# A change to a kernel

A Trainium2 kernel in raw Bass. Each change is traced through the code before it is run; then its result is given, and at the end why.

## The inputs

From the reference program:

~~~python
kernel_name = 'mk_decoder_preln_d1_seqx_r8_ec0aa5'
~~~

The reference program's inputs, by name, type and shape:

~~~text
x: float32 [2, 256, 256]
ctx_2048: float32 [2, 512, 256]
mask_BxS2_bk0: bool [2, 512]
L0_attn_Wq: float32 [256, 256]
L0_attn_bq: float32 [256]
L0_attn_Wk: float32 [256, 256]
L0_attn_bk: float32 [256]
L0_attn_Wv: float32 [256, 256]
L0_attn_bv: float32 [256]
L0_attn_Wo: float32 [256, 256]
L0_attn_bo: float32 [256]
L0_ffn_router_weight: float32 [16, 256]
L0_ffn_router_bias: float32 [16]
L0_ffn_gate_up_proj: float32 [16, 256, 512]
L0_ffn_gate_up_proj_bias: float32 [16, 512]
L0_ffn_down_proj: float32 [16, 256, 256]
L0_ffn_down_proj_bias: float32 [16, 256]
~~~

## The kernel

This version passes the check below.

~~~python
from contextlib import ExitStack
import concourse.bass as bass
from concourse import mybir
F32 = mybir.dt.float32
F32R = mybir.dt.float32r
BF16 = mybir.dt.bfloat16
U8 = mybir.dt.uint8
ALU = mybir.AluOpType
ACT = mybir.ActivationFunctionType
AX = mybir.AxisListType
P = 128
B, S, D = 2, 256, 256
M = 512
H, DH = 16, 16
E, F = 16, 256
TOP_K = 4
T = B * S
NC = T // P
QC = S // P
KD = D // P
KM = M // P
HG = 4
NG = H // HG
G8 = P // DH
HP = 32
EPS = 1e-5
ALPHA, LIMIT = 1.702, 7.0
NEG = -1e30
GU = 2 * F * KD
DW = D * KD
def decoder_layer(nc, x_d, ctx_d, ctxT_d, wqkv_d, wo_d, params_d, rows_d, mask_d, dbias_d, we_d, out_d):
    ctx = ExitStack()
    with ctx:
        def sb(name, shape, dt=F32):
            return ctx.enter_context(nc.sbuf_tensor(name, shape, dt))
        def sem(name):
            return ctx.enter_context(nc.semaphore(name))
        PS = ctx.enter_context(nc.psum_tensor("PS", [P, 8, 512], F32))
        x = sb("x", [P, NC, D])
        ctx_sb = sb("ctx_sb", [P, B * KM, D])
        ctxT = sb("ctxT", [P, B * KD, M])
        wqkv = sb("wqkv", [P, 3, KD, D])
        wo = sb("wo", [P, KD, D])
        params = sb("params", [P, 4 + 4 * E + KD * E])
        rows = sb("rows", [P, 2 * D + E])
        mask8 = sb("mask8", [1, B * M], U8)
        dbias = sb("dbias", [E, D])
        raw_g = [sb(f"raw_g{i}", [P, GU]) for i in range(2)]
        raw_w = [sb(f"raw_w{i}", [P, DW]) for i in range(2)]
        bq, bk = params[:, 0:2], params[:, 2:4]
        gub = params[:, 4:4 + 4 * E].rearrange("p (e g m) -> p e g m", e=E, g=2)
        routerT = params[:, 4 + 4 * E:].rearrange("p (k e) -> p k e", k=KD)
        bv_b, bo_b, rb_b = rows[:, 0:D], rows[:, D:2 * D], rows[:, 2 * D:]
        ident = sb("ident", [P, P])
        ident_bf = sb("ident_bf", [P, P], BF16)
        causal = sb("causal", [P, P], BF16)
        headmask = sb("headmask", [P, G8])
        ones_bf = sb("ones_bf", [1, P], BF16)
        warm = sb("warm", [P, 512], BF16)
        half = sb("half", [P, NC])
        ones_f = sb("ones_f", [P, E])
        one1 = sb("one1", [1, P])
        xb = sb("xb", [P, NC, D])
        xn = sb("xn", [P, NC, D])
        xT = sb("xT", [P, KD, T])
        qT = sb("qT", [P, KD, T])
        kT = sb("kT", [P, KD, T])
        kblk = sb("kblk", [P, B * KD, G8, S])
        vp = sb("vp", [P, NC, H, HP])
        pr0 = sb("pr0", [P, HG, P])
        pr1 = sb("pr1", [P, HG, S])
        pt0 = sb("pt0", [P, HG, P])
        pt1 = sb("pt1", [P, QC, HG, P])
        nmax = sb("nmax", [P, 2, HG])
        osum = sb("osum", [P, NG, T])
        rsum = sb("rsum", [P, QC, H])
        att = sb("att", [P, NC, D])
        attT = sb("attT", [P, KD, T])
        x2 = sb("x2", [P, NC, D])
        x3 = sb("x3", [P, NC, D])
        stats = sb("stats", [P, NC, 6])
        mv = sb("mv", [P, NC, 2])
        ve = sb("ve", [P, NC])
        rstd = sb("rstd", [P, NC])
        maskf = sb("maskf", [1, B * M])
        pen = sb("pen", [1, B * M], BF16)
        valid1 = sb("valid1", [1, B])
        valid = sb("valid", [P, B])
        xmax = sb("xmax", [P, NC])
        xbias = sb("xbias", [P, NC])
        xsum = sb("xsum", [P, NC])
        xrec = sb("xrec", [P, NC])
        xrv = sb("xrv", [P, NC])
        xp = [pr1[:, 0:2, :].rearrange("p a b -> p (a b)"), pr1[:, 2:4, :].rearrange("p a b -> p (a b)")]
        xpt = [pt1[:, 0], pt1[:, 1]]
        logits = sb("logits", [P, NC, E])
        top8 = sb("top8", [P, NC, 8])
        gt = sb("gt", [P, NC, E])
        eq = sb("eq", [P, NC, E])
        rank = sb("rank", [P, NC, E])
        need = sb("need", [P, NC])
        cnt = sb("cnt", [P, NC])
        within = sb("within", [P, NC, E])
        sel_eq = sb("sel_eq", [P, NC, E])
        sel = sb("sel", [P, NC, E])
        dlog = sb("dlog", [P, NC, E])
        elog = sb("elog", [P, NC, E])
        esel = sb("esel", [P, NC, E])
        etot = sb("etot", [P, NC])
        erec = sb("erec", [P, NC])
        score = sb("score", [P, NC, E])
        scoreT = sb("scoreT", [E, T])
        XH = sb("XH", [P, KD, T], F32R)
        XL = sb("XL", [P, KD, T], F32R)
        WHg = [sb(f"WHg{i}", [P, KD, 2, F], F32R) for i in range(2)]
        WLg = [sb(f"WLg{i}", [P, KD, 2, F], F32R) for i in range(2)]
        WHd = [sb(f"WHd{i}", [P, KD, D], F32R) for i in range(2)]
        WLd = [sb(f"WLd{i}", [P, KD, D], F32R) for i in range(2)]
        HH = [sb(f"HH{i}", [P, KD, T], F32R) for i in range(2)]
        HL = [sb(f"HL{i}", [P, KD, T], F32R) for i in range(2)]
        bup1 = sb("bup1", [P, E, 2])
        gcl, sig, glu, upc, hid = (kblk[:, i // 2, 4 * (i % 2):4 * (i % 2) + 4, :].rearrange("p (m h) s -> p m (h s)", m=2)
                                   for i in range(5))
        acc = x3
        x_in, qkv_in, param_in, row_in, ctx_in, ctxT_in, wo_in, mask_in, dbias_in = (
            sem(n) for n in ("x_in", "qkv_in", "param_in", "row_in", "ctx_in", "ctxT_in", "wo_in", "mask_in", "dbias_in"))
        raw_g_in = [sem(f"raw_g_in{i}") for i in range(2)]
        raw_w_in = [sem(f"raw_w_in{i}") for i in range(2)]
        const_step, const_done, ident_done, warm_done = (sem(n) for n in ("const_step", "const_done", "ident_done", "warm_done"))
        dve_step = sem("dve_step")
        bn_done, stat_done, rstd_done, xn_done = sem("bn_done"), sem("stat_done"), sem("rstd_done"), sem("xn_done")
        lnT_done, xT0_done, xT1_done = sem("lnT_done"), sem("xT0_done"), sem("xT1_done")
        q_ps, k_ps, v_ps = sem("q_ps"), sem("k_ps"), sem("v_ps")
        q_done, k_done, v_done = sem("q_done"), sem("k_done"), sem("v_done")
        kblk_dve, kblk_pool = sem("kblk_dve"), sem("kblk_pool")
        sc_done, max_done, exp_done, pT_done = sem("sc_done"), sem("max_done"), sem("exp_done"), sem("pT_done")
        pt0_done, pt1_done, av_done, o_done = sem("pt0_done"), sem("pt1_done"), sem("av_done"), sem("o_done")
        back_done, att_done, attT0_done, attT1_done, proj_done = (
            sem(n) for n in ("back_done", "att_done", "attT0_done", "attT1_done", "proj_done"))
        pen_done, valid_ps, valid_done = sem("pen_done"), sem("valid_ps"), sem("valid_done")
        xs_done, xbias_done, xexp_done, xpT_done = sem("xs_done"), sem("xbias_done"), sem("xexp_done"), sem("xpT_done")
        xpt_done, xav_done, x3_done = sem("xpt_done"), sem("xav_done"), sem("x3_done")
        xh_done, xl_done = sem("xh_done"), sem("xl_done")
        logit_ps, dlog_done, elog_done, score_done = sem("logit_ps"), sem("dlog_done"), sem("elog_done"), sem("score_done")
        scoreT_ps, scoreT_done, dbias_ps = sem("scoreT_ps"), sem("scoreT_done"), sem("dbias_ps")
        whg_done, wlg_done, whd_done, wld_done = sem("whg_done"), sem("wlg_done"), sem("whd_done"), sem("wld_done")
        gu_done, gcl_done, upc_done, sig_done, glu_done = (
            sem(n) for n in ("gu_done", "gcl_done", "upc_done", "sig_done", "glu_done"))
        hid_done, hh_done, hl_done, y_done, acc_done = (
            sem(n) for n in ("hid_done", "hh_done", "hl_done", "y_done", "acc_done"))
        out_done = sem("out_done")
        block = ctx.enter_context(nc.Block())
        def wait(eng, s, value):
            if not isinstance(value, int) or value > 0:
                eng.wait_ge(s, value)
        def all_experts(eng, body):
            for e in (0, 1):
                body(e, e, 0)
            with eng.Fori(1, E // 2 - 1) as pair:
                for slot in (0, 1):
                    body(pair * 2 + slot, slot, pair)
            for e in (E - 2, E - 1):
                body(e, e % 2, e // 2)
        xv = x_d.rearrange("b (c p) d -> p (b c) d", p=P)
        ov = out_d.rearrange("b (c p) d -> p (b c) d", p=P)
        @block.sync
        def _(sp):
            sp.dma_start(x[:, :, :], xv).then_inc(x_in, 16)
            sp.dma_start(wqkv[:, :, :, :], wqkv_d).then_inc(qkv_in, 16)
            for e in range(2):
                sp.dma_start(raw_g[e][:, :], we_d[e, :, 0:GU]).then_inc(raw_g_in[e], 16)
                sp.dma_start(raw_w[e][:, :], we_d[e, :, GU:]).then_inc(raw_w_in[e], 16)
            sp.dma_start(wo[:, :, :], wo_d).then_inc(wo_in, 16)
            sp.dma_start(ctxT[:, :, :], ctxT_d).then_inc(ctxT_in, 16)
            sp.dma_start(ctx_sb[:, :, :], ctx_d.rearrange("b (c p) d -> p (b c) d", p=P)).then_inc(ctx_in, 16)
            with sp.Fori(1, E // 2) as pair:
                for slot in (0, 1):
                    sp.wait_ge(wlg_done, pair * 2 + slot - 1)
                    expert = we_d[bass.ts(pair * 2 + slot, 1)].rearrange("e p n -> p (e n)")
                    sp.dma_start(raw_g[slot][:, :], expert[:, 0:GU]).then_inc(raw_g_in[slot], 16)
                    sp.wait_ge(wld_done, pair * 2 + slot - 1)
                    sp.dma_start(raw_w[slot][:, :], expert[:, GU:]).then_inc(raw_w_in[slot], 16)
            for c in range(NC):
                sp.wait_ge(acc_done, NC * (E + 1) - NC + c + 1)
                sp.dma_start(ov[:, c, :], acc[:, c, :]).then_inc(out_done, 16)
            sp.wait_ge(out_done, 16 * NC)
        @block.gpsimd
        def _(pool):
            step = [0]
            def link(ins):
                step[0] += 1
                ins.then_inc(const_step, 1)
                pool.wait_ge(const_step, step[0])
            g = nc.gpsimd
            g.memset(warm[:, :], 0.0).then_inc(warm_done, 1)
            g.memset(half[:, :], -0.5)
            link(g.memset(ident[:, :], 0.0))
            g.affine_select(out=ident[:, :], in_=ident[:, :], compare_op=ALU.not_equal, fill=1.0, base=0,
                            pattern=[[-1, P]], channel_multiplier=1).then_inc(ident_done, 1)
            link(g.memset(causal[:, :], 0.0))
            link(g.affine_select(out=causal[:, :], in_=causal[:, :], compare_op=ALU.is_ge, fill=NEG, base=0,
                                 pattern=[[-1, P]], channel_multiplier=1))
            pool.wait_ge(ident_done, 1)
            g.tensor_copy(ident_bf[:, :], ident[:, :])
            link(g.memset(headmask[:, :], 1.0))
            link(g.affine_select(out=headmask[:, :], in_=headmask[:, :], compare_op=ALU.is_ge, fill=0.0, base=0,
                                 pattern=[[-DH, G8]], channel_multiplier=1))
            link(g.affine_select(out=headmask[:, :], in_=headmask[:, :], compare_op=ALU.is_ge, fill=0.0, base=DH - 1,
                                 pattern=[[DH, G8]], channel_multiplier=-1))
            g.memset(ones_bf[:, :], 1.0)
            g.memset(ones_f[:, :], 1.0)
            g.memset(one1[:, :], 1.0)
            g.memset(vp[:, :, :, DH:HP], 1.0)
            def rstds(n):
                pool.wait_ge(stat_done, n + 1)
                g.tensor_tensor(rstd[:, :], ve[:, :], half[:, :], ALU.pow).then_inc(rstd_done, 1)
            rstds(0)
            pool.wait_ge(row_in, 16)
            pool.wait_ge(x_in, 16)
            for c in range(NC):
                i = g.tensor_tensor(xb[:, c, :], x[:, c, :], bo_b, ALU.add)
            i.then_inc(const_done, 1)
            for k in range(KD):
                pool.wait_ge(k_done, k + 1)
                for h in range(G8):
                    i = g.tensor_scalar(kblk[:, KD + k, h, :], kT[:, k, S:T], headmask[:, h:h + 1], None, ALU.mult)
                i.then_inc(kblk_pool, 1)
            def low_gate_up(e, slot):
                wait(pool, whg_done, e + 1)
                wait(pool, gu_done, (e - 1) * 4)
                g.tensor_tensor(WLg[slot][:, :, :, :].rearrange("p k g f -> p (k g f)"), raw_g[slot][:, :],
                                WHg[slot][:, :, :, :].rearrange("p k g f -> p (k g f)").bitcast(F32), ALU.subtract
                                ).then_inc(wlg_done, 1)
            def low_down(e, slot):
                wait(pool, whd_done, e + 1)
                wait(pool, y_done, (e - 1) * 2)
                g.tensor_tensor(WLd[slot][:, :, :].rearrange("p k d -> p (k d)"), raw_w[slot][:, :],
                                WHd[slot][:, :, :].rearrange("p k d -> p (k d)").bitcast(F32), ALU.subtract
                                ).then_inc(wld_done, 1)
            low_gate_up(0, 0)
            low_down(0, 0)
            low_gate_up(1, 1)
            rstds(1)
            rstds(2)
            def expert(e, slot, pair):
                for m in range(2):
                    pool.wait_ge(sig_done, e * 2 + (m + 1))
                    wait(pool, hid_done, e * 2 + (m - 1))
                    g.tensor_tensor(glu[:, m, :], gcl[:, m, :], sig[:, m, :], ALU.mult).then_inc(glu_done, 1)
                if not isinstance(e, int) or e + 2 < E:
                    low_gate_up(e + 2, slot)
                if not isinstance(e, int) or e + 1 < E:
                    low_down(e + 1, 1 - slot)
            all_experts(pool, expert)
        @block.scalar
        def _(act):
            a = nc.scalar
            act.dma_start(rows[:, :], rows_d.rearrange("(a n) -> a n", a=1).to_broadcast([P, 2 * D + E])).then_inc(row_in, 16)
            act.dma_start(params[:, :], params_d).then_inc(param_in, 16)
            act.dma_start(mask8[:, :], mask_d.rearrange("(a n) -> a n", a=1)).then_inc(mask_in, 16)
            act.dma_start(dbias[:, :], dbias_d).then_inc(dbias_in, 16)
            a.preload_act_table_set("natural_log_exp_and_others")
            act.wait_ge(lnT_done, 2)
            a.activation(xT[:, :, S:T], PS[:, 1, :].rearrange("p (k n) -> p k n", k=KD), ACT.Copy).then_inc(xT1_done, 1)
            def exps(v):
                u, qc = divmod(v, 2)
                if v >= 2:
                    act.wait_ge(pT_done, v - 1)
                for h in range(HG):
                    if h % 2 == 0:
                        act.wait_ge(max_done, 3 * u + 1 + qc * (1 + h // 2))
                    if qc == 0:
                        i = a.activation(pr0[:, h, :], PS[:, 0, h * P:(h + 1) * P], ACT.Exp, bias=nmax[:, 0, h:h + 1])
                    else:
                        i = a.activation(pr1[:, h, :], PS[:, 1 + h // 2, (h % 2) * S:(h % 2 + 1) * S], ACT.Exp,
                                         bias=nmax[:, 1, h:h + 1])
                i.then_inc(exp_done, 1)
            NV = 2 * B * NG
            for v in range(NV + 2):
                if v < NV:
                    exps(v)
                if 1 <= v <= NV and (v - 1) % 2 == 1:
                    w = v - 1
                    act.wait_ge(pT_done, w + 1)
                    if w >= 2:
                        act.wait_ge(av_done, w - 1)
                    a.activation(pt1[:, :, :, :].rearrange("p c h q -> p (c h q)"),
                                 PS[:, 4:6, :].rearrange("p b n -> p (b n)"), ACT.Copy).then_inc(pt1_done, 1)
                if v >= 2 and (v - 2) % 2 == 1:
                    u = (v - 2) // 2
                    b, hg = divmod(u, NG)
                    act.wait_ge(av_done, 2 * u + 2)
                    a.activation(osum[:, hg, b * S:(b + 1) * S], PS[:, 6 + u % 2, 0:S], ACT.Copy).then_inc(o_done, 1)
            def high_gate_up(e, slot, pair):
                act.wait_ge(raw_g_in[slot], pair * 16 + 16)
                wait(act, gu_done, (e - 1) * 4)
                a.activation(WHg[slot][:, :, :, :].rearrange("p k g f -> p (k g f)"), raw_g[slot][:, :], ACT.Copy
                             ).then_inc(whg_done, 1)
            def high_down(e, slot, pair):
                act.wait_ge(raw_w_in[slot], pair * 16 + 16)
                wait(act, y_done, (e - 1) * 2)
                a.activation(WHd[slot][:, :, :].rearrange("p k d -> p (k d)"), raw_w[slot][:, :], ACT.Copy
                             ).then_inc(whd_done, 1)
            act.wait_ge(lnT_done, 4)
            a.activation(attT[:, :, S:T], PS[:, 1, :].rearrange("p (k n) -> p k n", k=KD), ACT.Copy).then_inc(attT1_done, 1)
            high_gate_up(0, 0, 0)
            high_down(0, 0, 0)
            high_gate_up(1, 1, 0)
            act.wait_ge(lnT_done, 6)
            a.activation(xT[:, :, S:T], PS[:, 3, :].rearrange("p (k n) -> p k n", k=KD), ACT.Copy).then_inc(xT1_done, 1)
            for c in range(NC + 1):
                if c < NC:
                    act.wait_ge(xbias_done, c + 1)
                    if c >= 2:
                        act.wait_ge(xpT_done, c - 1)
                    a.activation(xp[c % 2], PS[:, 4 + c % 2, :], ACT.Exp, bias=xbias[:, c:c + 1], scale=D ** -0.5,
                                 accum_out=xsum[:, c:c + 1]).then_inc(xexp_done, 1)
                if c >= 1:
                    w = c - 1
                    act.wait_ge(xpT_done, w + 1)
                    if w >= 2:
                        act.wait_ge(xav_done, w - 1)
                    a.activation(xpt[w % 2].rearrange("p h q -> p (h q)"), PS[:, 6 + w % 2, :], ACT.Copy
                                 ).then_inc(xpt_done, 1)
            act.wait_ge(lnT_done, 8)
            a.activation(xT[:, :, S:T], PS[:, 3, :].rearrange("p (k n) -> p k n", k=KD), ACT.Copy).then_inc(xT1_done, 1)
            for j in range(2):
                act.wait_ge((xT0_done, xT1_done)[j], 3)
                a.activation(XH[:, :, j * S:(j + 1) * S], xT[:, :, j * S:(j + 1) * S], ACT.Copy).then_inc(xh_done, 1)
            act.wait_ge(dlog_done, 1)
            a.activation(elog[:, :, :], dlog[:, :, :], ACT.Exp).then_inc(elog_done, 1)
            def expert(e, slot, pair):
                for m in range(2):
                    act.wait_ge(gcl_done, e * 2 + (m + 1))
                    wait(act, glu_done, e * 2 + (m - 1))
                    a.activation(sig[:, m, :], gcl[:, m, :], ACT.Sigmoid, scale=ALPHA).then_inc(sig_done, 1)
                def high(m):
                    act.wait_ge(hid_done, e * 2 + (m + 1))
                    wait(act, y_done, (e - 1) * 2)
                    a.activation(HH[slot][:, m, :], hid[:, m, :], ACT.Copy).then_inc(hh_done, 1)
                high(0)
                if not isinstance(e, int) or e + 2 < E:
                    high_gate_up(e + 2, slot, pair + 1)
                high(1)
                if not isinstance(e, int) or e + 1 < E:
                    high_down(e + 1, 1 - slot, pair + slot)
            all_experts(act, expert)
        @block.vector
        def _(dve):
            v_ = nc.vector
            step = [0]
            def link(ins):
                step[0] += 1
                ins.then_inc(dve_step, 1)
                dve.wait_ge(dve_step, step[0])
            def row_stats(src, c):
                v_.bn_stats(stats[:, c, :], src[:, c, :]).then_inc(bn_done, 1)
            def normalise(src, n):
                dve.wait_ge(bn_done, (n + 1) * NC)
                for c in range(NC):
                    i = v_.bn_aggr(mv[:, c, :], stats[:, c, :])
                link(i)
                v_.tensor_scalar(ve[:, :], mv[:, :, 1], EPS, None, ALU.add).then_inc(stat_done, 1)
                dve.wait_ge(rstd_done, n + 1)
                for c in range(NC):
                    v_.tensor_scalar(xn[:, c, :], src[:, c, :], mv[:, c, 0:1], rstd[:, c:c + 1], ALU.subtract, ALU.mult
                                     ).then_inc(xn_done, 1)
            dve.wait_ge(x_in, 16)
            for c in range(NC):
                row_stats(x, c)
            normalise(x, 0)
            dve.wait_ge(lnT_done, 1)
            v_.tensor_copy(xT[:, :, 0:S], PS[:, 0, :].rearrange("p (k n) -> p k n", k=KD)).then_inc(xT0_done, 1)
            dve.wait_ge(param_in, 16)
            v_.tensor_scalar(bup1[:, :, :], gub[:, :, 1, :], 1.0, None, ALU.add)
            dve.wait_ge(mask_in, 16)
            link(v_.tensor_copy(maskf[:, :], mask8[:, :]))
            v_.tensor_scalar(pen[:, :], maskf[:, :], -1.0, -NEG, ALU.add, ALU.mult).then_inc(pen_done, 1)
            v_.tensor_reduce(valid1[:, :], maskf[:, :].rearrange("p (b m) -> p b m", b=B), AX.X, ALU.max).then_inc(pen_done, 1)
            for m in range(KD):
                dve.wait_ge(q_ps, m + 1)
                v_.tensor_scalar(qT[:, m, :], PS[:, 2 + m, :], bq[:, m:m + 1], DH ** -0.25, ALU.add, ALU.mult
                                 ).then_inc(q_done, 1)
            for m in range(KD):
                dve.wait_ge(k_ps, m + 1)
                v_.tensor_scalar(kT[:, m, :], PS[:, 4 + m, :], bk[:, m:m + 1], DH ** -0.25, ALU.add, ALU.mult
                                 ).then_inc(k_done, 1)
            for k in range(KD):
                dve.wait_ge(k_done, k + 1)
                dve.wait_ge(const_done, 1)
                for h in range(G8):
                    i = v_.tensor_scalar(kblk[:, k, h, :], kT[:, k, 0:S], headmask[:, h:h + 1], None, ALU.mult)
                i.then_inc(kblk_dve, 1)
            dve.wait_ge(row_in, 16)
            for c in range(NC):
                dve.wait_ge(v_ps, c // 2 * 2 + 2)
                v_.tensor_tensor(vp[:, c, :, 0:DH], PS[:, 6 + c // 2, (c % 2) * D:(c % 2 + 1) * D].rearrange("p (h d) -> p h d", d=DH),
                                 bv_b.rearrange("p (h d) -> p h d", d=DH), ALU.add).then_inc(v_done, 1)
            NV = 2 * B * NG
            for v in range(NV + 3):
                if v < NV:
                    u = v // 2
                    if v >= 2:
                        dve.wait_ge(exp_done, v - 1)
                    if v % 2 == 0:
                        dve.wait_ge(sc_done, 3 * u + 1)
                        v_.tensor_reduce(nmax[:, 0, :], PS[:, 0, :].rearrange("p (h k) -> p h k", h=HG), AX.X, ALU.max,
                                         negate=True).then_inc(max_done, 1)
                    else:
                        for j in range(2):
                            dve.wait_ge(sc_done, 3 * u + 2 + j)
                            v_.tensor_reduce(nmax[:, 1, 2 * j:2 * j + 2], PS[:, 1 + j, :].rearrange("p (h k) -> p h k", h=2),
                                             AX.X, ALU.max, negate=True).then_inc(max_done, 1)
                if 1 <= v <= NV and (v - 1) % 2 == 0:
                    w = v - 1
                    dve.wait_ge(pT_done, w + 1)
                    if w >= 2:
                        dve.wait_ge(av_done, w - 1)
                    v_.tensor_copy(pt0[:, :, :].rearrange("p h q -> p (h q)"), PS[:, 3, :]).then_inc(pt0_done, 1)
                if v >= 4 and (v - 4) % (2 * NG) == 2 * NG - 2:
                    b = (v - 4) // (2 * NG)
                    dve.wait_ge(back_done, b + 1)
                    heads = PS[:, 4:6, :].rearrange("p c (h i) -> p c h i", i=HP)
                    link(v_.reciprocal(rsum[:, :, :], heads[:, :, :, DH]))
                    for qc in range(QC):
                        v_.tensor_tensor(att[:, b * QC + qc, :].rearrange("p (h i) -> p h i", i=DH), heads[:, qc, :, 0:DH],
                                         rsum[:, qc, :].unsqueeze(2).to_broadcast([P, H, DH]), ALU.mult).then_inc(att_done, 1)
            dve.wait_ge(lnT_done, 3)
            v_.tensor_copy(attT[:, :, 0:S], PS[:, 0, :].rearrange("p (k n) -> p k n", k=KD)).then_inc(attT0_done, 1)
            dve.wait_ge(const_done, 1)
            for c in range(NC):
                dve.wait_ge(proj_done, c + 1)
                link(v_.tensor_tensor(x2[:, c, :], PS[:, (4, 5, 2, 3)[c], 0:D], xb[:, c, :], ALU.add))
                row_stats(x2, c)
            normalise(x2, 1)
            dve.wait_ge(lnT_done, 5)
            v_.tensor_copy(xT[:, :, 0:S], PS[:, 2, :].rearrange("p (k n) -> p k n", k=KD)).then_inc(xT0_done, 1)
            dve.wait_ge(valid_ps, 1)
            v_.tensor_copy(valid[:, :], PS[:, 0, 0:B]).then_inc(valid_done, 1)
            dve.wait_ge(valid_done, 1)
            for c in range(NC + 2):
                if c < NC:
                    dve.wait_ge(xs_done, c + 1)
                    link(v_.tensor_reduce(xmax[:, c:c + 1], PS[:, 4 + c % 2, :], AX.X, ALU.max))
                    v_.tensor_scalar(xbias[:, c:c + 1], xmax[:, c:c + 1], -(D ** -0.5), None, ALU.mult
                                     ).then_inc(xbias_done, 1)
                if c >= 2:
                    w = c - 2
                    dve.wait_ge(xexp_done, w + 1)
                    link(v_.reciprocal(xrec[:, w:w + 1], xsum[:, w:w + 1]))
                    link(v_.tensor_tensor(xrv[:, w:w + 1], xrec[:, w:w + 1], valid[:, w // QC:w // QC + 1], ALU.mult))
                    dve.wait_ge(xav_done, w + 1)
                    v_.scalar_tensor_tensor(out=x3[:, w, :], in0=PS[:, w % 2, 0:D], scalar=xrv[:, w:w + 1],
                                            in1=x2[:, w, :], op0=ALU.mult, op1=ALU.add).then_inc(x3_done, 1)
                    dve.wait_ge(x3_done, w + 1)
                    row_stats(x3, w)
            normalise(x3, 2)
            dve.wait_ge(lnT_done, 7)
            v_.tensor_copy(xT[:, :, 0:S], PS[:, 2, :].rearrange("p (k n) -> p k n", k=KD)).then_inc(xT0_done, 1)
            for j in range(2):
                dve.wait_ge(xh_done, j + 1)
                half_ = slice(j * S, (j + 1) * S)
                v_.tensor_tensor(XL[:, :, half_], xT[:, :, half_], XH[:, :, half_].bitcast(F32), ALU.subtract).then_inc(xl_done, 1)
            dve.wait_ge(logit_ps, 1)
            link(v_.tensor_tensor(logits[:, :, :], PS[:, 4, 0:NC * E].rearrange("p (c e) -> p c e", e=E),
                                  rb_b.unsqueeze(1).to_broadcast([P, NC, E]), ALU.add))
            for c in range(NC):
                i = v_.max(top8[:, c, :], logits[:, c, :])
            link(i)
            kth = top8[:, :, TOP_K - 1:TOP_K].to_broadcast([P, NC, E])
            v_.tensor_tensor(dlog[:, :, :], logits[:, :, :], top8[:, :, 0:1].to_broadcast([P, NC, E]), ALU.subtract
                             ).then_inc(dlog_done, 1)
            v_.tensor_tensor(gt[:, :, :], logits[:, :, :], kth, ALU.is_gt)
            link(v_.tensor_tensor(eq[:, :, :], logits[:, :, :], kth, ALU.is_equal))
            link(v_.tensor_reduce(cnt[:, :], gt[:, :, :], AX.X, ALU.add))
            v_.tensor_scalar(need[:, :], cnt[:, :], -1.0, float(TOP_K), ALU.mult, ALU.add)
            for c in range(NC):
                i = v_.tensor_tensor_scan(rank[:, c, :], ones_f[:, :], eq[:, c, :], 0.0, ALU.mult, ALU.add)
            link(i)
            link(v_.tensor_tensor(within[:, :, :], rank[:, :, :], need[:, :].unsqueeze(2).to_broadcast([P, NC, E]), ALU.is_le))
            link(v_.tensor_tensor(sel_eq[:, :, :], eq[:, :, :], within[:, :, :], ALU.mult))
            link(v_.tensor_tensor(sel[:, :, :], sel_eq[:, :, :], gt[:, :, :], ALU.add))
            dve.wait_ge(elog_done, 1)
            link(v_.tensor_tensor(esel[:, :, :], elog[:, :, :], sel[:, :, :], ALU.mult))
            link(v_.tensor_reduce(etot[:, :], esel[:, :, :], AX.X, ALU.add))
            link(v_.reciprocal(erec[:, :], etot[:, :]))
            v_.tensor_tensor(score[:, :, :], esel[:, :, :], erec[:, :].unsqueeze(2).to_broadcast([P, NC, E]), ALU.mult
                             ).then_inc(score_done, 1)
            dve.wait_ge(scoreT_ps, 1)
            v_.tensor_copy(scoreT[:, :], PS[0:E, 5, :]).then_inc(scoreT_done, 1)
            def weighted_sum(e, slot, chunks):
                for c in chunks:
                    if c % 2 == 0:
                        dve.wait_ge(y_done, e * 2 + (c // 2 + 1))
                    dve.wait_ge(acc_done, e * NC + (c + 1))
                    v_.scalar_tensor_tensor(out=acc[:, c, :], in0=PS[:, 4 + 2 * slot + c // 2, (c % 2) * D:(c % 2 + 1) * D],
                                            scalar=score[:, c, bass.ds(e, 1)], in1=acc[:, c, :], op0=ALU.mult, op1=ALU.add
                                            ).then_inc(acc_done, 1)
            def expert(e, slot, pair):
                def clamp_gate(m):
                    dve.wait_ge(gu_done, e * 4 + (2 * m + 1))
                    wait(dve, glu_done, e * 2 + (m - 1))
                    v_.tensor_scalar(gcl[:, m, :], PS[:, 2 * m, :], gub[:, bass.ds(e, 1), 0, m], LIMIT, ALU.add, ALU.min
                                     ).then_inc(gcl_done, 1)
                def clamp_up(m):
                    dve.wait_ge(gu_done, e * 4 + (2 * m + 2))
                    wait(dve, hid_done, e * 2 + (m - 1))
                    v_.tensor_scalar(upc[:, m, :], PS[:, 2 * m + 1, :], bup1[:, bass.ds(e, 1), m], 1.0 - LIMIT, ALU.add, ALU.max
                                     ).then_inc(upc_done, 1)
                def product(m):
                    dve.wait_ge(glu_done, e * 2 + (m + 1))
                    dve.wait_ge(upc_done, e * 2 + (m + 1))
                    wait(dve, hl_done, e * 2 + (m - 1))
                    v_.scalar_tensor_tensor(out=hid[:, m, :], in0=upc[:, m, :], scalar=1.0 + LIMIT, in1=glu[:, m, :],
                                            op0=ALU.min, op1=ALU.mult).then_inc(hid_done, 1)
                def low(m):
                    dve.wait_ge(hh_done, e * 2 + (m + 1))
                    v_.tensor_tensor(HL[slot][:, m, :], hid[:, m, :], HH[slot][:, m, :].bitcast(F32), ALU.subtract
                                     ).then_inc(hl_done, 1)
                clamp_gate(0)
                clamp_up(0)
                clamp_gate(1)
                product(0)
                clamp_up(1)
                low(0)
                product(1)
                if isinstance(e, int) and e == 0:
                    low(1)
                    for c in range(NC):
                        dve.wait_ge(dbias_ps, c // 2 * 2 + 2)
                        v_.tensor_tensor(acc[:, c, :], PS[:, 6 + c // 2, (c % 2) * D:(c % 2 + 1) * D], x3[:, c, :], ALU.add
                                         ).then_inc(acc_done, 1)
                else:
                    weighted_sum(e - 1, 1 - slot, (0, 1))
                    low(1)
                    weighted_sum(e - 1, 1 - slot, (2, 3))
            all_experts(dve, expert)
            weighted_sum(E - 1, (E - 1) % 2, range(NC))
        @block.tensor
        def _(pe):
            t = nc.tensor
            def transposes(src, bank, ready=None, n=0):
                for c in range(NC):
                    if ready is not None:
                        pe.wait_ge(ready, n * NC + c + 1)
                    for k in range(KD):
                        i = t.transpose(PS[:, bank + c // 2, (k * 2 + c % 2) * P:(k * 2 + c % 2 + 1) * P],
                                        src[:, c, k * P:(k + 1) * P], ident[:, :])
                    if c % 2 == 1:
                        i.then_inc(lnT_done, 1)
            pe.wait_ge(warm_done, 1)
            for _ in range(16):
                t.matmul(PS[:, 7, :], warm[:, 0:P], warm[:, :], start=True, stop=True)
            pe.wait_ge(ident_done, 1)
            transposes(xn, 0, xn_done, 0)
            pe.wait_ge(qkv_in, 16)
            pe.wait_ge(xT0_done, 1)
            pe.wait_ge(xT1_done, 1)
            for j, (bank, done) in enumerate(((2, q_ps), (4, k_ps))):
                for m in range(KD):
                    for k in range(KD):
                        i = t.matmul(PS[:, bank + m, :], wqkv[:, j, k, m * P:(m + 1) * P], xT[:, k, :], start=(k == 0), stop=(k == KD - 1))
                    i.then_inc(done, 1)
            for c in range(NC):
                for k in range(KD):
                    i = t.matmul(PS[:, 6 + c // 2, (c % 2) * D:(c % 2 + 1) * D], xT[:, k, c * P:(c + 1) * P], wqkv[:, 2, k, :],
                                 start=(k == 0), stop=(k == KD - 1))
                i.then_inc(v_ps, 1)
            NV = 2 * B * NG
            pe.wait_ge(q_done, KD)
            def scores(v):
                u, qc = divmod(v, 2)
                b, hg = divmod(u, NG)
                g, h0 = hg // 2, (hg % 2) * HG
                if b == 0:
                    pe.wait_ge(kblk_dve, g + 1)
                else:
                    pe.wait_ge(kblk_pool, g + 1)
                if v >= 2:
                    pe.wait_ge(exp_done, v - 1)
                q = qT[:, g, b * S + qc * P:b * S + (qc + 1) * P]
                keys = kblk[:, b * KD + g]
                if qc == 0:
                    out = PS[:, 0, :].rearrange("p (h k) -> p h k", h=HG)
                    t.matmul(out, q, keys[:, h0:h0 + HG, 0:P], start=True, stop=False)
                    t.matmul(out, ident_bf[:, :], causal[:, :].unsqueeze(1).to_broadcast([P, HG, P]), start=False, stop=True
                             ).then_inc(sc_done, 1)
                else:
                    for j in range(2):
                        out = PS[:, 1 + j, :].rearrange("p (h k) -> p h k", h=2)
                        t.matmul(out, q, keys[:, h0 + 2 * j:h0 + 2 * j + 2, :], start=True, stop=False)
                        t.matmul(out[:, :, P:S], ident_bf[:, :], causal[:, :].unsqueeze(1).to_broadcast([P, 2, P]),
                                 start=False, stop=True).then_inc(sc_done, 1)
            def turn(v):
                pe.wait_ge(exp_done, v + 1)
                if v % 2 == 0:
                    if v >= 2:
                        pe.wait_ge(pt0_done, v // 2)
                    for h in range(HG):
                        i = t.transpose(PS[:, 3, h * P:(h + 1) * P], pr0[:, h, :], ident[:, :])
                else:
                    if v >= 2:
                        pe.wait_ge(pt1_done, v // 2)
                    if v > 2 * NG + 2:
                        pe.wait_ge(att_done, QC)
                    for kc in range(QC):
                        for h in range(HG):
                            i = t.transpose(PS[:, 4 + kc, h * P:(h + 1) * P], pr1[:, h, kc * P:(kc + 1) * P], ident[:, :])
                i.then_inc(pT_done, 1)
            def values(v):
                u, qc = divmod(v, 2)
                b, hg = divmod(u, NG)
                if v == 0:
                    pe.wait_ge(v_done, NC)
                if qc == 0:
                    pe.wait_ge(pt0_done, u + 1)
                    if u >= 2:
                        pe.wait_ge(o_done, u - 1)
                else:
                    pe.wait_ge(pt1_done, u + 1)
                for kc in range(qc + 1):
                    for h in range(HG):
                        p = pt0[:, h, :] if qc == 0 else pt1[:, kc, h, :]
                        i = t.matmul(PS[HP * h:HP * (h + 1), 6 + u % 2, qc * P:(qc + 1) * P], vp[:, b * QC + kc, hg * HG + h, :], p,
                                     start=(kc == 0), stop=(kc == qc))
                i.then_inc(av_done, 1)
            def turn_back(b):
                u = (b + 1) * NG - 1
                pe.wait_ge(o_done, u + 1)
                pe.wait_ge(pt1_done, min(u + 2, B * NG))
                for qc in range(QC):
                    for hg in range(NG):
                        i = t.transpose(PS[:, 4 + qc, hg * P:(hg + 1) * P], osum[:, hg, b * S + qc * P:b * S + (qc + 1) * P], ident[:, :])
                i.then_inc(back_done, 1)
            for v in range(NV + 3):
                if v < NV:
                    scores(v)
                if 1 <= v <= NV:
                    turn(v - 1)
                if 2 <= v <= NV + 1:
                    values(v - 2)
                if v >= 4 and (v - 4) % (2 * NG) == 2 * NG - 2:
                    turn_back((v - 4) // (2 * NG))
            pe.wait_ge(att_done, NC)
            transposes(att, 0)
            pe.wait_ge(wo_in, 16)
            for c in range(NC):
                if c % 2 == 0:
                    pe.wait_ge((attT0_done, attT1_done)[c // 2], 1)
                for k in range(KD):
                    i = t.matmul(PS[:, (4, 5, 2, 3)[c], 0:D], attT[:, k, c * P:(c + 1) * P], wo[:, k, :], start=(k == 0), stop=(k == KD - 1))
                i.then_inc(proj_done, 1)
            transposes(xn, 2, xn_done, 1)
            pe.wait_ge(pen_done, 2)
            pe.wait_ge(ctxT_in, 16)
            t.matmul(PS[:, 0, 0:B], one1[:, :], valid1[:, :], start=True, stop=True).then_inc(valid_ps, 1)
            for c in range(NC + 2):
                if c < NC:
                    if c % 2 == 0:
                        pe.wait_ge((xT0_done, xT1_done)[c // 2], 2)
                    if c >= 2:
                        pe.wait_ge(xexp_done, c - 1)
                    b = c // QC
                    for k in range(KD):
                        t.matmul(PS[:, 4 + c % 2, :], xT[:, k, c * P:(c + 1) * P], ctxT[:, b * KD + k, :], start=(k == 0), stop=False)
                    t.matmul(PS[:, 4 + c % 2, :], ones_bf[:, :], pen[:, b * M:(b + 1) * M], start=False, stop=True
                             ).then_inc(xs_done, 1)
                if 1 <= c <= NC:
                    w = c - 1
                    pe.wait_ge(xexp_done, w + 1)
                    if w >= 2:
                        pe.wait_ge(xpt_done, w - 1)
                    for j in range(KM):
                        i = t.transpose(PS[:, 6 + w % 2, j * P:(j + 1) * P], xp[w % 2][:, j * P:(j + 1) * P], ident[:, :])
                    i.then_inc(xpT_done, 1)
                if c >= 2:
                    w = c - 2
                    pe.wait_ge(xpt_done, w + 1)
                    if w == 0:
                        pe.wait_ge(ctx_in, 16)
                        pe.wait_ge(valid_done, 1)
                    if w >= 2:
                        pe.wait_ge(x3_done, w - 1)
                    for j in range(KM):
                        i = t.matmul(PS[:, w % 2, 0:D], xpt[w % 2][:, j, :], ctx_sb[:, (w // QC) * KM + j, :], start=(j == 0), stop=(j == KM - 1))
                    i.then_inc(xav_done, 1)
            transposes(xn, 2, xn_done, 2)
            pe.wait_ge(xT0_done, 3)
            pe.wait_ge(xT1_done, 3)
            for c in range(NC):
                for k in range(KD):
                    i = t.matmul(PS[:, 4, c * E:(c + 1) * E], xT[:, k, c * P:(c + 1) * P], routerT[:, k, :], start=(k == 0), stop=(k == KD - 1))
            i.then_inc(logit_ps, 1)
            def gate_up(e, slot):
                pe.wait_ge(wlg_done, e + 1)
                for m in range(2):
                    for part in range(2):
                        wait(pe, gcl_done if part == 0 else upc_done, e * 2 + (m - 1))
                        n = 0
                        for k in range(KD):
                            for w, xx in ((WHg, XH), (WHg, XL), (WLg, XH)):
                                i = t.matmul(PS[:, 2 * m + part, :], w[slot][:, k, part, m * P:(m + 1) * P], xx[:, k, :],
                                             start=(n == 0), stop=(n == 3 * KD - 1))
                                n += 1
                        i.then_inc(gu_done, 1)
            def down(e, slot):
                pe.wait_ge(hl_done, e * 2 + 2)
                pe.wait_ge(wld_done, e + 1)
                wait(pe, acc_done, (e - 1) * NC)
                for c in range(NC):
                    n = 0
                    for k in range(KD):
                        for hh, w in ((HH, WHd), (HL, WHd), (HH, WLd)):
                            i = t.matmul(PS[:, 4 + 2 * slot + c // 2, (c % 2) * D:(c % 2 + 1) * D], hh[slot][:, k, c * P:(c + 1) * P],
                                         w[slot][:, k, :], start=(n == 0), stop=(n == 3 * KD - 1))
                            n += 1
                    if c % 2 == 1:
                        i.then_inc(y_done, 1)
            pe.wait_ge(xl_done, KD)
            gate_up(0, 0)
            pe.wait_ge(score_done, 1)
            for c in range(NC):
                i = t.transpose(PS[0:E, 5, c * P:(c + 1) * P], score[:, c, :], ident[:, :])
            i.then_inc(scoreT_ps, 1)
            def weighted_biases():
                pe.wait_ge(scoreT_done, 1)
                pe.wait_ge(dbias_in, 16)
                for c in range(NC):
                    t.matmul(PS[:, 6 + c // 2, (c % 2) * D:(c % 2 + 1) * D], scoreT[:, c * P:(c + 1) * P], dbias[:, :], start=True, stop=True
                             ).then_inc(dbias_ps, 1)
            def both(e, slot, pair):
                if not isinstance(e, int) or e + 1 < E:
                    gate_up(e + 1, 1 - slot)
                if isinstance(e, int) and e == 0:
                    weighted_biases()
                down(e, slot)
            all_experts(pe, both)
def kernel(**inputs):
    import numpy as np
    import concourse.bacc as bacc
    from concourse.bass_utils import run_bass_kernel_spmd
    a = {n: np.ascontiguousarray(v) for n, v in inputs.items()}
    def rows_in(w):
        return w.reshape(-1, P, w.shape[-1]).transpose(1, 0, 2)
    wqkv = np.stack([rows_in(a[f"L0_attn_W{n}"].T) for n in "qkv"], axis=1)
    wo = rows_in(a["L0_attn_Wo"].T)
    gub = a["L0_ffn_gate_up_proj_bias"].reshape(E, KD, P, 2).transpose(2, 0, 3, 1)
    params = np.concatenate([a["L0_attn_bq"].reshape(KD, P).T, a["L0_attn_bk"].reshape(KD, P).T, gub.reshape(P, -1),
                             rows_in(a["L0_ffn_router_weight"].T).reshape(P, -1)], axis=1)
    rows = np.concatenate([a["L0_attn_bv"], a["L0_attn_bo"], a["L0_ffn_router_bias"]])
    gup = a["L0_ffn_gate_up_proj"].reshape(E, KD, P, F, 2).transpose(0, 2, 1, 4, 3).reshape(E, P, GU)
    down = a["L0_ffn_down_proj"].reshape(E, KD, P, D).transpose(0, 2, 1, 3).reshape(E, P, DW)
    ctxT = a["ctx_2048"].transpose(2, 0, 1).reshape(KD, P, B, M).transpose(1, 2, 0, 3).reshape(P, B * KD, M)
    arrays = {
        "x_d": a["x"], "ctx_d": a["ctx_2048"], "ctxT_d": ctxT, "wqkv_d": wqkv, "wo_d": wo, "params_d": params,
        "rows_d": rows, "mask_d": a["mask_BxS2_bk0"].reshape(-1), "dbias_d": a["L0_ffn_down_proj_bias"],
        "we_d": np.concatenate([gup, down], axis=2),
    }
    arrays = {n: np.ascontiguousarray(v) for n, v in arrays.items()}
    nc = bacc.Bacc("TRN2", target_bir_lowering=False, num_devices=1)
    args = [nc.dram_tensor(n, v.shape, mybir.dt.from_np(v.dtype), kind="ExternalInput").ap() for n, v in arrays.items()]
    out = nc.dram_tensor("out_d", (B, S, D), F32, kind="ExternalOutput").ap()
    decoder_layer(nc, *args, out)
    got = run_bass_kernel_spmd(nc, [arrays], core_ids=[0])
    return got.results[0]["out_d"]
~~~

## The check

Each version is built for the chip and then run in the instruction-level simulator with its race detector on. The run must end, and the outputs must be finite and agree with the reference within bounds. A version can fail by a data race, a semaphore race, a deadlock, NaN or inf, wrong values, a read of memory that it has not written, or a refusal by the build. The simulator fills memory that was never written with NaN and refuses most reads of bytes that still belong to an earlier tile.

## Change 1, to the kernel above

~~~diff
--- before.py
+++ after.py
@@ -262,6 +262,21 @@
             a.preload_act_table_set("natural_log_exp_and_others")
             act.wait_ge(lnT_done, 2)
             a.activation(xT[:, :, S:T], PS[:, 1, :].rearrange("p (k n) -> p k n", k=KD), ACT.Copy).then_inc(xT1_done, 1)
+            def high_gate_up(e, slot, pair):
+                act.wait_ge(raw_g_in[slot], pair * 16 + 16)
+                wait(act, gu_done, (e - 1) * 4)
+                a.activation(WHg[slot][:, :, :, :].rearrange("p k g f -> p (k g f)"), raw_g[slot][:, :], ACT.Copy
+                             ).then_inc(whg_done, 1)
+            def high_down(e, slot, pair):
+                act.wait_ge(raw_w_in[slot], pair * 16 + 16)
+                wait(act, y_done, (e - 1) * 2)
+                a.activation(WHd[slot][:, :, :].rearrange("p k d -> p (k d)"), raw_w[slot][:, :], ACT.Copy
+                             ).then_inc(whd_done, 1)
+            act.wait_ge(lnT_done, 4)
+            a.activation(attT[:, :, S:T], PS[:, 1, :].rearrange("p (k n) -> p k n", k=KD), ACT.Copy).then_inc(attT1_done, 1)
+            high_gate_up(0, 0, 0)
+            high_down(0, 0, 0)
+            high_gate_up(1, 1, 0)
             def exps(v):
                 u, qc = divmod(v, 2)
                 if v >= 2:
@@ -291,21 +306,6 @@
                     b, hg = divmod(u, NG)
                     act.wait_ge(av_done, 2 * u + 2)
                     a.activation(osum[:, hg, b * S:(b + 1) * S], PS[:, 6 + u % 2, 0:S], ACT.Copy).then_inc(o_done, 1)
-            def high_gate_up(e, slot, pair):
-                act.wait_ge(raw_g_in[slot], pair * 16 + 16)
-                wait(act, gu_done, (e - 1) * 4)
-                a.activation(WHg[slot][:, :, :, :].rearrange("p k g f -> p (k g f)"), raw_g[slot][:, :], ACT.Copy
-                             ).then_inc(whg_done, 1)
-            def high_down(e, slot, pair):
-                act.wait_ge(raw_w_in[slot], pair * 16 + 16)
-                wait(act, y_done, (e - 1) * 2)
-                a.activation(WHd[slot][:, :, :].rearrange("p k d -> p (k d)"), raw_w[slot][:, :], ACT.Copy
-                             ).then_inc(whd_done, 1)
-            act.wait_ge(lnT_done, 4)
-            a.activation(attT[:, :, S:T], PS[:, 1, :].rearrange("p (k n) -> p k n", k=KD), ACT.Copy).then_inc(attT1_done, 1)
-            high_gate_up(0, 0, 0)
-            high_down(0, 0, 0)
-            high_gate_up(1, 1, 0)
             act.wait_ge(lnT_done, 6)
             a.activation(xT[:, :, S:T], PS[:, 3, :].rearrange("p (k n) -> p k n", k=KD), ACT.Copy).then_inc(xT1_done, 1)
             for c in range(NC + 1):
@@ -392,12 +392,14 @@
                     i = v_.tensor_scalar(kblk[:, k, h, :], kT[:, k, 0:S], headmask[:, h:h + 1], None, ALU.mult)
                 i.then_inc(kblk_dve, 1)
             dve.wait_ge(row_in, 16)
-            for c in range(NC):
-                dve.wait_ge(v_ps, c // 2 * 2 + 2)
-                v_.tensor_tensor(vp[:, c, :, 0:DH], PS[:, 6 + c // 2, (c % 2) * D:(c % 2 + 1) * D].rearrange("p (h d) -> p h d", d=DH),
-                                 bv_b.rearrange("p (h d) -> p h d", d=DH), ALU.add).then_inc(v_done, 1)
+            def take_values(b):
+                for c in range(b * QC, (b + 1) * QC):
+                    dve.wait_ge(v_ps, c // 2 * 2 + 2)
+                    v_.tensor_tensor(vp[:, c, :, 0:DH], PS[:, 6 + c // 2, (c % 2) * D:(c % 2 + 1) * D].rearrange("p (h d) -> p h d", d=DH),
+                                     bv_b.rearrange("p (h d) -> p h d", d=DH), ALU.add).then_inc(v_done, 1)
+            take_values(0)
             NV = 2 * B * NG
-            for v in range(NV + 3):
+            for v in range(NV + 4):
                 if v < NV:
                     u = v // 2
                     if v >= 2:
@@ -411,14 +413,16 @@
                             dve.wait_ge(sc_done, 3 * u + 2 + j)
                             v_.tensor_reduce(nmax[:, 1, 2 * j:2 * j + 2], PS[:, 1 + j, :].rearrange("p (h k) -> p h k", h=2),
                                              AX.X, ALU.max, negate=True).then_inc(max_done, 1)
+                if v == 1:
+                    take_values(1)
                 if 1 <= v <= NV and (v - 1) % 2 == 0:
                     w = v - 1
                     dve.wait_ge(pT_done, w + 1)
                     if w >= 2:
                         dve.wait_ge(av_done, w - 1)
                     v_.tensor_copy(pt0[:, :, :].rearrange("p h q -> p (h q)"), PS[:, 3, :]).then_inc(pt0_done, 1)
-                if v >= 4 and (v - 4) % (2 * NG) == 2 * NG - 2:
-                    b = (v - 4) // (2 * NG)
+                if v >= 5 and (v - 5) % (2 * NG) == 2 * NG - 2:
+                    b = (v - 5) // (2 * NG)
                     dve.wait_ge(back_done, b + 1)
                     heads = PS[:, 4:6, :].rearrange("p c (h i) -> p c h i", i=HP)
                     link(v_.reciprocal(rsum[:, :, :], heads[:, :, :, DH]))
@@ -561,11 +565,13 @@
                     for k in range(KD):
                         i = t.matmul(PS[:, bank + m, :], wqkv[:, j, k, m * P:(m + 1) * P], xT[:, k, :], start=(k == 0), stop=(k == KD - 1))
                     i.then_inc(done, 1)
-            for c in range(NC):
-                for k in range(KD):
-                    i = t.matmul(PS[:, 6 + c // 2, (c % 2) * D:(c % 2 + 1) * D], xT[:, k, c * P:(c + 1) * P], wqkv[:, 2, k, :],
-                                 start=(k == 0), stop=(k == KD - 1))
-                i.then_inc(v_ps, 1)
+            def project_values(b):
+                for c in range(b * QC, (b + 1) * QC):
+                    for k in range(KD):
+                        i = t.matmul(PS[:, 6 + c // 2, (c % 2) * D:(c % 2 + 1) * D], xT[:, k, c * P:(c + 1) * P], wqkv[:, 2, k, :],
+                                     start=(k == 0), stop=(k == KD - 1))
+                    i.then_inc(v_ps, 1)
+            project_values(0)
             NV = 2 * B * NG
             pe.wait_ge(q_done, KD)
             def scores(v):
@@ -610,10 +616,12 @@
             def values(v):
                 u, qc = divmod(v, 2)
                 b, hg = divmod(u, NG)
-                if v == 0:
-                    pe.wait_ge(v_done, NC)
+                if v % (2 * NG) == 0:
+                    pe.wait_ge(v_done, QC * (b + 1))
                 if qc == 0:
                     pe.wait_ge(pt0_done, u + 1)
+                    if u == 1:
+                        pe.wait_ge(v_done, NC)
                     if u >= 2:
                         pe.wait_ge(o_done, u - 1)
                 else:
@@ -632,15 +640,17 @@
                     for hg in range(NG):
                         i = t.transpose(PS[:, 4 + qc, hg * P:(hg + 1) * P], osum[:, hg, b * S + qc * P:b * S + (qc + 1) * P], ident[:, :])
                 i.then_inc(back_done, 1)
-            for v in range(NV + 3):
+            for v in range(NV + 4):
                 if v < NV:
                     scores(v)
+                if v == 1:
+                    project_values(1)
                 if 1 <= v <= NV:
                     turn(v - 1)
                 if 2 <= v <= NV + 1:
                     values(v - 2)
-                if v >= 4 and (v - 4) % (2 * NG) == 2 * NG - 2:
-                    turn_back((v - 4) // (2 * NG))
+                if v >= 5 and (v - 5) % (2 * NG) == 2 * NG - 2:
+                    turn_back((v - 5) // (2 * NG))
             pe.wait_ge(att_done, NC)
             transposes(att, 0)
             pe.wait_ge(wo_in, 16)
~~~

### Trace

Step 1. Hunks in order.
- Scalar queue, first hunk: the definitions of `high_gate_up` and `high_down`, the wait `act.wait_ge(lnT_done, 4)`, the copy of PS bank 1 into `attT[:, :, S:T]` with `attT1_done`, and three weight copies (`WHg[0]`, `WHd[0]`, `WHg[1]`) now stand before `exps` and its loop.
- Scalar queue, second hunk: the same lines are removed from after the attention loop.
- Vector queue: the `vp` evacuation becomes `take_values(b)`. `take_values(0)` stays before the loop (bank 6), and `take_values(1)` runs at v = 1 (bank 7). The loop grows to `NV + 4`, and the back step moves from v-4 to v-5.
- Tensor queue: V projection becomes `project_values(b)`, with batch 0 before the loop and batch 1 at v = 1 after `scores(1)`. The `v_done` waits are split, the loop is `NV + 4`, and `turn_back` moves to v-5.

Step 2. Names and operands. `take_values` and `project_values` contain the old instruction bodies with c over `range(b * QC, (b + 1) * QC)`, which is 0,1 and then 2,3. `high_gate_up` and `high_down` are defined before the loop and still serve `expert` later. No tensor is added, so SBUF space is unchanged. Engines, dtypes and shapes are those of the old operands.

Step 3. The moved scalar wait: who raises `lnT_done` to 4? The only increment is `i.then_inc(lnT_done, 1)` inside `transposes`, reached when `c % 2 == 1`, so each call adds 2. The calls in tensor queue order are:
- `transposes(xn, 0, xn_done, 0)` gives 2.
- `transposes(att, 0)` gives 4.
- `transposes(xn, 2, xn_done, 1)` gives 6.
- `transposes(xn, 2, xn_done, 2)` gives 8.

The value 4 therefore needs the second call. That call follows the whole attention loop and `pe.wait_ge(att_done, NC)`.

Step 4. What does the tensor queue need before that call? NV = 2*2*4 = 16.
- At v = 0 it runs `scores(0)`: wait `kblk_dve` 1, no `exp_done` wait, write bank 0, `sc_done` 1.
- At v = 1 it runs `scores(1)`: banks 1 and 2, `sc_done` 3. `project_values(1)` then writes bank 7 and brings `v_ps` to 4.
- `turn(0)` begins with `pe.wait_ge(exp_done, v + 1)`, which is `exp_done >= 1`.

`exp_done` is raised only by `i.then_inc(exp_done, 1)` in `exps` on the scalar queue.

Step 5. Can the scalar queue reach `exps(0)`? Its sequence is now: DMAs, table preload, `act.wait_ge(lnT_done, 2)`, copy of bank 1 to `xT`, then `act.wait_ge(lnT_done, 4)`. Everything after that, including `exps(0)`, comes later in the same in-order stream, and the page "PSUM — Partial Sum Buffer" of the Trainium skill describes the ScalarE queue as strict FIFO. The wait is an instruction in that stream, so `exps(0)` cannot pass it. Scalar needs `lnT_done` 4, the tensor queue needs `exp_done` 1 first, and that needs scalar past the wait. The cycle has no other supplier. In the old text the wait followed the attention loop, so all 16 `exp_done` increments came before it.

Step 6. Does another queue break the cycle? The vector queue performs `take_values(0)` once `v_ps` is 2.
- v = 0: waits `sc_done` 1 and reduces bank 0.
- v = 1: waits `sc_done` 2 and 3, reduces banks 1 and 2, then `take_values(1)` waits `v_ps` 4 and is satisfied.
- At w = 0 it waits `pT_done >= 1`, which comes from `turn(0)`, so it stops there.

The pool queue finishes its `kblk` work, then `low_gate_up(0, 0)` waits `whg_done` 1. That increment sits in the moved block behind the blocked scalar wait. The sync queue completes its first DMAs and then waits `wlg_done >= 1` in its `Fori`. All five queues stand still.

Step 7. Might a race appear before the stall? Among the accesses that do run are these.
- Bank 0: `scores(0)` writes after `pe.wait_ge(xT0_done, 1)`, so the vector copy out is finished.
- Bank 1: `scores(1)` writes after `pe.wait_ge(xT1_done, 1)`. The moved copy of bank 1 into `attT` would be a reader there, but it is held by its own wait and never runs.
- Bank 2: vector read it for `qT`, closed by `pe.wait_ge(q_done, KD)`.
- Banks 4 and 5: read by vector for `kT`, with no new writer before the stall, since `turn(1)` is not reached.
- Bank 6: written by `project_values(0)`, read by `take_values(0)` after `v_ps` 2. Its next writer would be `values(0)`, not reached.
- Bank 7: earlier written only by the warm matmuls on the same engine. `project_values(1)` writes and `take_values(1)` reads after `v_ps` 4; c = 2 gives 2//2*2+2 = 4, and c = 3 gives the same.

Step 8. SBUF before the stall. `vp` columns 0:DH are written by vector and DH:HP by pool, which are disjoint bytes. The `vp` reads lie in `values`, not reached. `nmax` is written at index 0 and then index 1, with no reader yet. No new unordered pair is found.

Step 9. The remaining rearrangements, briefly. At `values(0)`, b = 0 waits `v_done` 2, and u = 1 waits `v_done` 4 before the first use of bank 7, so batch 1's values would have left that bank. For the back step, b = 0 gives v-5 = 6, so v = 11, and b = 1 gives v-5 = 14, so v = 19, the last trip of `range(20)`. `turn(10)` at v = 11 uses bank 3 and precedes `turn_back(0)`. `turn(9)`, at v = 10, is the last odd turn before it, and `turn_back` waits `pt1_done` 5, the drain of that turn. `turn(11)` at v = 12 has 11 > 10 and waits `att_done` 2, supplied by vector at its own v = 11. The shift is consistent, so it adds no second fault.

Step 10. Weighing. The cycle of steps 3 to 5 rests on two semaphores, each with a single source, and on queue order alone, so it holds on every schedule. Nothing that executes before it shows a race, a bad read or an illegal operand. The forecast is a hang: scalar at `lnT_done >= 4`, tensor at `exp_done >= 1`.

Verdict before the run: it deadlocks (chance of passing: 1 in 100).

### Result

The version deadlocked.

~~~text
DeadlockException: Deadlock detected!
simulate(): machine quiescent with 33 timeline(s) still parked — deadlock:
  core 0 I-1312: parked on SemWait { wait: SyncWait { sync_type: semaphore, id: 135, ant_name: Some("exp_done"), wait_mode: sem_ge_imm, wait_value: Some(1), wait_reg: None }, receive_overhead_ns: 29 }
  core 0 I-161: parked on SemWait { wait: SyncWait { sync_type: semaphore, id: 165, ant_name: Some("whg_done"), wait_mode: sem_ge_imm, wait_value: Some(1), wait_reg: None }, receive_overhead_ns: 35 }
[cut]
~~~

## Trying a fix

Steps 3 to 5 found this: the tensor queue's wait for `exp_done` 1 and Pool's for `whg_done` 1 stand behind `act.wait_ge(lnT_done, 4)`. A repair can put that wait and its `attT` copy after the attention loop, leaving the three weight copies hoisted.

~~~diff
--- before.py
+++ after.py
@@ -273,6 +273,4 @@
                 a.activation(WHd[slot][:, :, :].rearrange("p k d -> p (k d)"), raw_w[slot][:, :], ACT.Copy
                              ).then_inc(whd_done, 1)
-            act.wait_ge(lnT_done, 4)
-            a.activation(attT[:, :, S:T], PS[:, 1, :].rearrange("p (k n) -> p k n", k=KD), ACT.Copy).then_inc(attT1_done, 1)
             high_gate_up(0, 0, 0)
             high_down(0, 0, 0)
@@ -307,4 +305,6 @@
                     act.wait_ge(av_done, 2 * u + 2)
                     a.activation(osum[:, hg, b * S:(b + 1) * S], PS[:, 6 + u % 2, 0:S], ACT.Copy).then_inc(o_done, 1)
+            act.wait_ge(lnT_done, 4)
+            a.activation(attT[:, :, S:T], PS[:, 1, :].rearrange("p (k n) -> p k n", k=KD), ACT.Copy).then_inc(attT1_done, 1)
             act.wait_ge(lnT_done, 6)
             a.activation(xT[:, :, S:T], PS[:, 3, :].rearrange("p (k n) -> p k n", k=KD), ACT.Copy).then_inc(xT1_done, 1)
~~~

The hoisted copies wait only for the first expert loads, so `exps(0)` becomes reachable, and `lnT_done` 4 is awaited after all 16 `exp_done` increments. The new exposure is that Pool and the sync queue advance on weights during attention, but `whg_done`, `wlg_done` and `wld_done` still order reuse of the raw buffers. The code the stall hid, split values and the later back step, keeps its bank 4, 5 and 7 handoffs and covers v = 19. A second fault is unlikely. Chance of passing: 93 in 100.

The patched version passed the check.

The run confirms that the stall is gone and that nothing it hid fails in the simulator; the patched version was not run on a chip. The patch cures the fault. It gives up only the early place of the wait and the `attT` copy, which could not run there, and keeps the early weight copies, though no run tested either hunk alone. The wait for `whg_done` 1 is found in step 6, not in "Steps 3 to 5".

## Why change 1 failed

The deciding rule comes from the code's in-order queues: a wait can end only if the increment that it needs does not itself depend on something behind that wait. Before the change, the scalar attention loop stood ahead of the wait for `lnT_done` 4. A chip would be harmed too: the Trainium skill's "Debugging Trainium Hangs" lists unsatisfiable semaphore waits as a cause of hangs.

The trace in hindsight. The forecast of a deadlock was right, and steps 3 to 5 decided it. Step 6's Pool wait on `whg_done` 1 appears in the message.

The printed part of the message leaves the scalar wait out, so that end of the cycle rests on the code. The patched version keeps the split into `take_values` and `project_values` and the shift to v-5. Its pass bears out step 9's finding that the shift is consistent, as far as the simulator's check goes. The trace named no second fault, and none appeared.

To carry over. When a block with a semaphore wait is moved earlier on its queue, find the increment that reaches the awaited count and check whether it depends, directly or through other queues, on something that now stands behind the wait.
